# Diagonal-tile attention for the first query tile: 32×32 VectorE transposes and row-tiled probability × value matmuls

A Trainium2 kernel in Tile, reviewed for correctness before it was run.

## The reference

~~~python
import numpy as np
import jax
import jax.numpy as jnp
def _softmax(x, axis=-1):
    return jax.nn.softmax(x, axis=axis)
def _gelu(x):
    return jax.nn.gelu(x, approximate=True)
def _silu(x):
    return jax.nn.silu(x)
def _sigmoid(x):
    return jax.nn.sigmoid(x)
def _layernorm(x, axis=-1, eps=1e-05):
    m = jnp.mean(x, axis=axis, keepdims=True)
    v = jnp.var(x, axis=axis, keepdims=True)
    return (x - m) / jnp.sqrt(v + eps)
def _scatter_add(tgt, idx, src, axis=0):
    return tgt.at[idx].add(src)
def _segment_sum(src, seg, n):
    return jax.ops.segment_sum(src, seg, n)
kernel_name = 'mk_recurrent_d1_jaxref_r8_f6554f'
def setup_inputs(seed: int=0):
    np.random.seed(seed)
    _w = jnp.asarray
    def _L0_attn_setup():
        import jax, jax.numpy as jnp
        import numpy as np
        B, L, D = (2, 256, 256)
        H, G, E = (16, 4, 128)
        KV = H // G
        OUT = D
        key = jax.random.key(seed)
        ks = jax.random.split(key, 12)
        s_in = 1.0 / np.sqrt(D)
        s_o = 1.0 / np.sqrt(H * E)
        return {'x': jax.random.normal(ks[0], (B, L, D), jnp.float32), 'Wq': jax.random.normal(ks[1], (D, H * E), jnp.float32) * s_in, 'bq': jnp.zeros((H * E,), jnp.float32), 'Wk': jax.random.normal(ks[2], (D, KV * E), jnp.float32) * s_in, 'bk': jnp.zeros((KV * E,), jnp.float32), 'Wv': jax.random.normal(ks[3], (D, KV * E), jnp.float32) * s_in, 'bv': jnp.zeros((KV * E,), jnp.float32), 'Wo': jax.random.normal(ks[4], (H * E, OUT), jnp.float32) * s_o, 'bo': jnp.zeros((OUT,), jnp.float32), 'gamma': jnp.ones((OUT,), jnp.float32), 'beta': jnp.zeros((OUT,), jnp.float32)}
    _L0_attn_in = _L0_attn_setup()
    def _L0_ffn_setup():
        import jax, jax.numpy as jnp
        import numpy as np
        HIDDEN = 256
        INTER = 1024
        BATCH, LOCAL_SEQ = (2, 512)
        key = jax.random.key(seed)
        k1, k2, k3 = jax.random.split(key, 3)
        h_shard = jax.random.normal(k1, (BATCH, LOCAL_SEQ, HIDDEN), dtype=jnp.float32)
        w_gate_up = jax.random.normal(k2, (2 * INTER, HIDDEN), dtype=jnp.float32) * 0.02
        w_down = jax.random.normal(k3, (HIDDEN, INTER), dtype=jnp.float32) * 0.02
        return {'h_shard': h_shard, 'w_gate_up': w_gate_up, 'w_down': w_down}
    _L0_ffn_in = _L0_ffn_setup()
    _d = {'L0_attn_x': _L0_attn_in['x'], 'L0_attn_Wq': _L0_attn_in['Wq'], 'L0_attn_bq': _L0_attn_in['bq'], 'L0_attn_Wk': _L0_attn_in['Wk'], 'L0_attn_bk': _L0_attn_in['bk'], 'L0_attn_Wv': _L0_attn_in['Wv'], 'L0_attn_bv': _L0_attn_in['bv'], 'L0_attn_Wo': _L0_attn_in['Wo'], 'L0_attn_bo': _L0_attn_in['bo'], 'L0_attn_gamma': _L0_attn_in['gamma'], 'L0_attn_beta': _L0_attn_in['beta'], 'L0_ffn_w_gate_up': _L0_ffn_in['w_gate_up'], 'L0_ffn_w_down': _L0_ffn_in['w_down']}
    _x0 = _d['L0_attn_x']
    _d['L0_attn_x'] = jax.random.normal(jax.random.fold_in(jax.random.key(seed), 1), (4, 512, 256), dtype=_x0.dtype)
    del _x0
    return _d
def reference(L0_attn_x, L0_attn_Wq, L0_attn_bq, L0_attn_Wk, L0_attn_bk, L0_attn_Wv, L0_attn_bv, L0_attn_Wo, L0_attn_bo, L0_attn_gamma, L0_attn_beta, L0_ffn_w_gate_up, L0_ffn_w_down):
    def _L0_attn_ref(x, Wq, bq, Wk, bk, Wv, bv, Wo, bo, gamma, beta):
        import jax, jax.numpy as jnp
        import numpy as np
        B, L, D = (2, 256, 256)
        H, G, E = (16, 4, 128)
        KV = H // G
        OUT = D
        b, l, _ = x.shape
        Q = (x @ Wq + bq).reshape(b, l, H, E)
        K = (x @ Wk + bk).reshape(b, l, KV, E)
        V = (x @ Wv + bv).reshape(b, l, KV, E)
        K = jnp.broadcast_to(K[:, :, None, :, :], (b, l, G, KV, E)).reshape(b, l, H, E)
        V = jnp.broadcast_to(V[:, :, None, :, :], (b, l, G, KV, E)).reshape(b, l, H, E)
        scores = jnp.einsum('blhe,bmhe->bhlm', Q, K) / np.sqrt(E).astype(np.float32)
        mask = jnp.triu(jnp.ones((l, l), jnp.float32), k=1) * -1000000000.0
        attn = jax.nn.softmax(scores + mask[None, None, :, :], axis=-1)
        ctx = jnp.einsum('bhlm,bmhe->blhe', attn, V).reshape(b, l, H * E)
        y = jax.nn.gelu(ctx @ Wo + bo, approximate=False)
        r = x + y
        mu = jnp.mean(r, axis=-1, keepdims=True)
        var = jnp.var(r, axis=-1, keepdims=True)
        return (r - mu) * jax.lax.rsqrt(var + 1e-05) * gamma + beta
    def _L0_ffn_ref(h_shard, w_gate_up, w_down):
        import jax, jax.numpy as jnp
        import numpy as np
        HIDDEN = 256
        INTER = 1024
        BATCH, LOCAL_SEQ = (2, 512)
        batch, local_seq, hidden = h_shard.shape
        gate_up = jnp.einsum('bsh,oh->bso', h_shard, w_gate_up)
        gate, up = jnp.split(gate_up, 2, axis=-1)
        h = jax.nn.silu(gate) * up
        out = jnp.einsum('bsi,hi->bsh', h, w_down)
        return out
    x = L0_attn_x
    xn = _layernorm(x, axis=-1)
    s = _L0_attn_ref(xn, L0_attn_Wq, L0_attn_bq, L0_attn_Wk, L0_attn_bk, L0_attn_Wv, L0_attn_bv, L0_attn_Wo, L0_attn_bo, L0_attn_gamma, L0_attn_beta)
    g = _silu(_L0_ffn_ref(xn, L0_ffn_w_gate_up, L0_ffn_w_down))
    x = x + s * g
    return x
_drawn_inputs = setup_inputs
def setup_inputs(seed=0):
    import zlib
    import numpy as np
    out = dict(_drawn_inputs(seed))
    spreads = {'L0_attn_bq': (0.0, 0.8),
     'L0_attn_bk': (0.0, 0.8),
     'L0_attn_bv': (0.0, 0.8),
     'L0_attn_bo': (0.0, 0.8),
     'L0_attn_gamma': (1.0, 0.6),
     'L0_attn_beta': (0.0, 0.8)}
    factors = {'L0_attn_Wq': 8.0,
     'L0_attn_Wk': 8.0,
     'L0_attn_Wv': 8.0,
     'L0_attn_Wo': 8.0,
     'L0_ffn_w_gate_up': 2.798}
    for name, (base, spread) in spreads.items():
        noise = np.random.default_rng([zlib.crc32(name.encode()), seed]).standard_normal(out[name].shape)
        drawn = base * np.exp(spread * noise) if base else spread * noise
        out[name] = jnp.asarray(drawn.astype(out[name].dtype))
    for name, factor in factors.items():
        out[name] = (out[name] * factor).astype(out[name].dtype)
    return out
~~~

## The kernel before

This version passed the check below.

~~~python
import math
from contextlib import ExitStack, contextmanager, nullcontext
import concourse.bass as bass
import concourse.tile as tile
from concourse import mybir
from concourse.bass import ds, ts
from concourse.masks import make_identity
from concourse._compat import with_exitstack
F32 = mybir.dt.float32
F32R = mybir.dt.float32r
AF = mybir.ActivationFunctionType
ALU = mybir.AluOpType
PSUM = bass.MemoryType.PSUM
DRAM = bass.MemoryType.DRAM
P = 128
EPS = 1e-5
S = 32
MASK = -1e9
HIGHEST = 3.4028235e38
TUNE = {'a0': 0.119, 'a1': 0.3, 's0': 0.673, 's1': 0.335, 't0': 0.293, 't1': 0.231, 'w0': 0.519, 'w1': 0.5, 'o0': -0.076, 'o1': 0.537, 'gelu_at': (0, 1), 'gelu_pos': 0.0, 'fin_g': 1, 'fin_pos': 0.616, 'gelu_behind': 'ctx', 'qd': (1, 2, 1, 0), 'l0': 0.295, 'l1': 0.095, 'l2': 0.234, 'end': {'tab': -1.229, 'T1': 0.136, 'W1': 0.362, 'T0': 0.1, 'W0': 1.019, 'Ob': 0.072, 'Obs': 0.05, 'O1': 0.6, 'O1s': 0, 'O0': 1.0199999999999998, 'key': 'ctx', 'keyb': 'pT', 'G3': 0.1, 'F3': 0.101, 'Gb': 0.5, 'Fb': 0.65, 'vec': True}}
@with_exitstack
def kernel_body(
    ctx: ExitStack,
    tc: tile.TileContext,
    x: bass.AP,
    wq: bass.AP,
    bqT: bass.AP,
    wk: bass.AP,
    bkT: bass.AP,
    wv: bass.AP,
    bvT: bass.AP,
    wo: bass.AP,
    bo: bass.AP,
    gamma: bass.AP,
    beta: bass.AP,
    wguT: bass.AP,
    wdT: bass.AP,
    out: bass.AP,
):
    nc = tc.nc
    B, L, D = x.shape
    E = bqT.shape[0]
    H = bqT.shape[1]
    KV = bkT.shape[1]
    G = H // KV
    INTER = wdT.shape[0]
    NT = L // P
    ND = D // P
    NI = INTER // P
    assert E == P and L == 512 and KV * E == 512 and G == 4 and ND == 2
    SCALE = 1.0 / math.sqrt(E)
    const = ctx.enter_context(tc.tile_pool(name="const", bufs=1))
    work = ctx.enter_context(tc.tile_pool(name="work", bufs=2))
    psum = ctx.enter_context(tc.tile_pool(name="psum", bufs=2, space=PSUM))
    dram = ctx.enter_context(tc.tile_pool(name="dram", bufs=1, space=DRAM))
    latest = {}
    @contextmanager
    def behind(*keys):
        with ExitStack() as stack:
            for k in keys:
                for ins in latest[k]:
                    stack.enter_context(tc.issue_after(ins.ins))
            yield
    def pair(tag, bufs, name, n=512):
        return work.tile([P, 2, n], F32R, tag=tag, bufs=bufs, name=name)
    def split_psum(dst, src, bias=None):
        hi, lo = dst[:, 0], dst[:, 1]
        if bias is None:
            first = nc.scalar.copy(hi, src)
            second = nc.vector.tensor_tensor(lo, src, hi.bitcast(F32), ALU.subtract)
        else:
            first = nc.scalar.activation(hi, src, AF.Identity, bias=bias)
            second = nc.vector.scalar_tensor_tensor(lo, src, bias, hi.bitcast(F32), ALU.add, ALU.subtract)
        return first, second
    def product(out_ap, lhs, rhs, first, last, **kw):
        nc.tensor.matmul(out_ap, lhs[0], rhs[0], start=first, stop=False, **kw)
        nc.tensor.matmul(out_ap, lhs[0], rhs[1], start=False, stop=False, **kw)
        nc.tensor.matmul(out_ap, lhs[1], rhs[0], start=False, stop=last, **kw)
    mhalf = const.tile([P, NT], F32, name="mhalf")
    nc.gpsimd.memset(mhalf, -0.5)
    warm = const.tile([P, 1], F32, name="warm")
    nc.scalar.activation(warm, mhalf[:, 0:1], AF.Silu)
    def split_sbuf(dst, src, hi_on, lo_on):
        if hi_on is nc.scalar:
            nc.scalar.copy(dst[0], src)
        else:
            hi_on.tensor_scalar(dst[0], src, 1.0, 1.0, ALU.mult, ALU.mult)
        lo_on.tensor_tensor(dst[1], src, dst[0].bitcast(F32), ALU.subtract)
    def load_w(name, views, hi_on=None, lo_on=None):
        st = work.tile([P, 1024], F32, tag="stage", bufs=2, name=f"st_{name}")
        at = 0
        for v in views:
            n = math.prod(v.shape[1:])
            dst = st[:, ds(at, n)]
            if len(v.shape) == 3:
                dst = dst.rearrange("p (a n) -> p a n", a=v.shape[1])
            nc.sync.dma_start(dst, v)
            at += n
        w = work.tile([P, 2, 1024], F32R, tag="w", bufs=10, name=f"w_{name}")
        n = 512
        for k in range(1024 // n):
            split_sbuf(
                (w[:, 0, ts(k, n)], w[:, 1, ts(k, n)]), st[:, ts(k, n)], hi_on or nc.gpsimd, lo_on or nc.gpsimd
            )
        return w
    p_tiles = [const.tile([P, NT, L], F32, name=f"p{k}") for k in range(2)]
    def clear(p, n):
        for t in range(NT - 1):
            nc.gpsimd.memset(p[:, t, ds(n - P + (t + 1) * S, P - (t + 1) * S)], 0.0)
    def load_x(b):
        if b < 2:
            t = work.tile([P, NT, D], F32, tag="xT", bufs=2, name=f"x_{b}")
        else:
            t = p_tiles[0][:, ts(b - 2, 2)].rearrange("p a n -> p (a n)").rearrange("p (t d) -> p t d", d=D)
        if b > 0:
            nc.sync.dma_start(t, x[b].rearrange("(t p) d -> p t d", p=P))
        return t
    gu_v = wguT.rearrange("(c p) (u f) -> c p u f", p=P, u=2)
    wd_v = wdT.rearrange("(f p) n -> p f n", p=P)
    wq_v = wq.rearrange("(c p) (r g e) -> c g p r e", p=P, r=G, g=KV)
    wo_v = wo.rearrange("(r g e) n -> g e r n", r=G, g=KV)
    xs = {0: load_x(0)}
    st_first = work.tile([P, ND, 2, 2, P], F32, tag="stage", bufs=2, name="st_gu0")
    def load_first(f):
        for c in range(ND):
            nc.sync.dma_start(st_first[:, c, :, f], gu_v[c][:, :, ts(f, P)])
    for t in range(0, NT, 2):
        for k in range(2):
            nc.sync.dma_start(xs[0][:, t + k], x[0, ts(t + k, P)])
        load_first(t // 2)
    w_first = work.tile([P, 2, 1024], F32R, tag="w", bufs=10, name="w_gu0")
    def split_first(f, lo_on=None):
        v = w_first.rearrange("p s (c u f n) -> p s c u f n", c=ND, u=2, f=2)
        for c in range(ND):
            split_sbuf((v[:, 0, c, :, f], v[:, 1, c, :, f]), st_first[:, c, :, f], nc.scalar, lo_on or nc.gpsimd)
    ident = const.tile([P, P], F32, name="ident")
    make_identity(nc, ident)
    warm_up = psum.tile([P, P], F32, tag="y0", bufs=1, name="warm_up")
    for _ in range(16):
        nc.tensor.transpose(warm_up, ident, ident)
    mv = const.tile([P, B, NT, 2], F32, name="mv")
    rstd = const.tile([P, B, NT], F32, name="rstd")
    def moments(dst, src, name):
        st = work.tile([P, nc.vector.BN_STATS_DIM], F32, tag="st", bufs=4, name=name)
        nc.vector.bn_stats(st, src)
        nc.vector.bn_aggr(dst, st)
    def inverse_root(dst, var):
        nc.vector.tensor_scalar(dst, var, EPS, 1.0, ALU.add, ALU.mult)
        nc.gpsimd.tensor_tensor(dst, dst, mhalf[:, : dst.shape[1]], ALU.pow)
    def stats(b, t0, t1):
        for t in range(t0, t1):
            moments(mv[:, b, t], xs[b][:, t], f"st_{b}_{t}")
        inverse_root(rstd[:, b, t0:t1], mv[:, b, t0:t1, 1])
    xT_dram = [dram.tile([P, ND, 2, L], F32, tag=f"xT{b}", name=f"xT_dram_{b}") for b in range(B)]
    fin_dram = [dram.tile([P, NT, 3, D], F32, tag=f"fin{b}", name=f"fin_dram_{b}") for b in range(B)]
    def normed(b, t):
        xn = work.tile([P, D], F32, tag="xn", bufs=2, name=f"xn_{b}_{t}")
        nc.vector.tensor_scalar(
            xn, xs[b][:, t], mv[:, b, t, 0:1], rstd[:, b, t : t + 1], ALU.subtract, ALU.mult
        )
        nc.sync.dma_start(fin_dram[b][:, t, 0], xn)
        return xn
    xT = {}
    def transposed(b, t):
        if t == 0:
            xT[b] = [pair("pt", 4, f"xT_{b}_{c}") for c in range(ND)]
        xn = [normed(b, t), normed(b, t + 1)]
        pt = psum.tile([P, ND, 2, P], F32, tag="t", bufs=2, name=f"pxt_{b}_{t}")
        for c in range(ND):
            for k in range(2):
                nc.tensor.transpose(pt[:, c, k], xn[k][:, ts(c, P)], ident)
        for c in range(ND):
            dst = xT[b][c][:, :, ds(t * P, 2 * P)]
            latest["xT"] = split_psum(dst, pt[:, c].rearrange("p k q -> p (k q)"))
        if t + 2 == NT:
            for c in range(ND):
                nc.sync.dma_start(xT_dram[b][:, c], xT[b][c].bitcast(F32))
    def reload(b):
        xT[b] = [pair("xT", 2, f"xT_{b}_{c}_again") for c in range(ND)]
        for c in range(ND):
            nc.sync.dma_start(xT[b][c].bitcast(F32), xT_dram[b][:, c])
    def x_pair(b, c):
        return xT[b][c][:, 0], xT[b][c][:, 1]
    stats(0, 0, 1)
    stats(0, 1, 2)
    stats(0, 2, 3)
    stats(0, 3, 4)
    transposed(0, 0)
    split_first(0)
    transposed(0, 2)
    split_first(1)
    wgu = [w_first]
    mask = const.tile([P, L], F32, name="mask")
    nc.gpsimd.memset(mask, 0.0)
    for r in range(G):
        nc.gpsimd.affine_select(
            out=mask[ts(r, S), ds(L - S, S)],
            in_=mask[ts(r, S), ds(L - S, S)],
            compare_op=ALU.is_ge,
            fill=MASK / SCALE,
            base=0,
            pattern=[[-1, S]],
            channel_multiplier=1,
        )
    for s in range(1, 4):
        with behind("xT"):
            wgu.append(
                load_w(
                    f"gu{s}",
                    [gu_v[c][:, :, ts(s, 256)] for c in range(ND)],
                    nc.scalar,
                    nc.gpsimd if s == 2 else nc.vector,
                )
            )
    for b in range(1, B):
        xs[b] = load_x(b)
    wd = [load_w(f"d{s}", [wd_v[:, ts(s, 4)]]) for s in range(2)]
    bq_sb = const.tile([P, H], F32, name="bq_sb")
    bk_sb = const.tile([P, KV], F32, name="bk_sb")
    bv_sb = const.tile([P, KV], F32, name="bv_sb")
    bo_sb = const.tile([P, D], F32, name="bo_sb")
    gb_sb = work.tile([P, 2, D], F32, tag="q0", bufs=2, name="gb_sb")
    gamma_sb, beta_sb = gb_sb[:, 0], gb_sb[:, 1]
    nc.sync.dma_start(gamma_sb, gamma.partition_broadcast(P))
    nc.sync.dma_start(beta_sb, beta.partition_broadcast(P))
    nc.sync.dma_start(bk_sb, bkT)
    nc.sync.dma_start(bq_sb, bqT)
    nc.sync.dma_start(bv_sb, bvT)
    nc.sync.dma_start(bo_sb, bo.partition_broadcast(P))
    ff_tags = [("s", 2), ("s", 2), ("t", 2), ("t", 2), ("mm", 1), ("c", 1)]
    def h_tiles(b):
        if b % 2 == 0 or b + 1 == B:
            for k in range(2 if b % 2 == 0 else 1):
                t = work.tile([P, G, 2, L], F32R, tag="q", bufs=2, name=f"hq_{b}_{k}")
                yield from (t[:, r] for r in range(G))
        else:
            yield from (pair("k", 4, f"hk_{b}_{k}") for k in range(4))
        if b % 2:
            yield from (pair("v", 5, f"hv_{b}_{k}") for k in range(4))
    n_ff = 0
    places = None
    inner = {}
    def gate_up(b, f):
        nonlocal n_ff, places
        ps = []
        w = wgu[f // 2]
        for u in range(2):
            tags = ff_tags if b + 1 < B else ff_tags[:4]
            tag, bufs = tags[n_ff % len(tags)]
            n_ff += 1
            ps.append(psum.tile([P, L], F32, tag=tag, bufs=bufs, name=f"pg_{b}_{f}_{u}"))
        parts = 2 if (b, f) == (0, 0) else 1
        n = L // parts
        for m in range(parts):
            for u in range(2):
                for c in range(ND):
                    at = c * 512 + u * 256 + (f % 2) * P
                    hi, lo = x_pair(b, c)
                    product(
                        ps[u][:, ts(m, n)],
                        (w[:, 0, ds(at, P)], w[:, 1, ds(at, P)]),
                        (hi[:, ts(m, n)], lo[:, ts(m, n)]),
                        m == 0 and c == 0,
                        c == ND - 1,
                        skip_group_check=parts > 1,
                    )
        h = work.tile([P, L], F32, tag="ctx", bufs=2, name=f"h_{b}_{f}")
        nc.scalar.activation(h, ps[0], AF.Silu)
        nc.vector.tensor_tensor(h, h, ps[1], ALU.mult)
        if f == 0:
            places = h_tiles(b)
        hT = next(places)
        nc.scalar.copy(hT[:, 0], h)
        nc.vector.tensor_tensor(hT[:, 1], h, hT[:, 0].bitcast(F32), ALU.subtract)
        inner[b, f] = hT
    def down(b, t):
        pd = psum.tile([P, D], F32, tag=f"y{t % 2}", bufs=1, name=f"pd_{b}_{t}")
        for f in range(NI):
            hT = inner[b, f][:, :, ts(t, P)]
            w = wd[f // 4][:, :, ts(f % 4, D)]
            product(pd, (hT[:, 0], hT[:, 1]), (w[:, 0], w[:, 1]), f == 0, f == NI - 1)
        g = work.tile([P, 3, D], F32, tag="gate", bufs=2, name=f"gate_{b}_{t}")
        latest.setdefault("gate", []).append(nc.scalar.activation(g[:, 0], pd, AF.Silu))
        eng = nc.gpsimd if b + 1 < B else nc.vector
        eng.tensor_tensor(g[:, 1], g[:, 0], gamma_sb, ALU.mult)
        eng.tensor_tensor(g[:, 2], g[:, 0], beta_sb, ALU.mult)
        eng.tensor_tensor(g[:, 2], g[:, 2], xs[b][:, t], ALU.add)
        nc.sync.dma_start(fin_dram[b][:, t, 1:], g[:, 1:])
    kT, vv, qT, probs, pT, ctxT = {}, {}, {}, {}, {}, {}
    wqs, wos = {}, {}
    q0, k0 = {}, {}
    banks = ["mm", "c"]
    def free_bank():
        banks.append(banks.pop(0))
        return banks[-1]
    def whole(dst, t):
        nc.gpsimd.tensor_tensor(dst, t[:, 0].bitcast(F32), t[:, 1].bitcast(F32), ALU.add)
    def keys(b, g):
        pk = psum.tile([P, L], F32, tag=free_bank(), bufs=1, name=f"pk_{b}_{g}")
        for c in range(ND):
            at = c * 512 + g * E
            product(pk, (wk_sb[:, 0, ds(at, E)], wk_sb[:, 1, ds(at, E)]), x_pair(b, c), c == 0, c == ND - 1)
        k = pair("k", 4, f"kT_{b}_{g}")
        split_psum(k, pk, bk_sb[:, g : g + 1])
        kT[b, g] = k
        k0[b, g] = work.tile([P, P], F32, tag="k0", bufs=2, name=f"k0_{b}_{g}")
        whole(k0[b, g], k[:, :, :P])
    def values(b, t):
        pv = psum.tile([P, KV * E], F32, tag=free_bank(), bufs=1, name=f"pv_{b}_{t}")
        for c in range(ND):
            xp = x_pair(b, c)
            product(
                pv,
                (xp[0][:, ts(t, P)], xp[1][:, ts(t, P)]),
                (wv_sb[:, 0, ts(c, 512)], wv_sb[:, 1, ts(c, 512)]),
                c == 0,
                c == ND - 1,
            )
        v = pair("v", 5, f"v_{b}_{t}")
        split_psum(v, pv)
        vv[b, t] = v
    def queries(b, g, r):
        h = r * KV + g
        pq = psum.tile([P, L], F32, tag=free_bank(), bufs=1, name=f"pq_{b}_{h}")
        w = wqs[g]
        for c in range(ND):
            at = c * 512 + r * E
            product(pq, (w[:, 0, ds(at, E)], w[:, 1, ds(at, E)]), x_pair(b, c), c == 0, c == ND - 1)
        if r == 0:
            qT[b, g] = work.tile([P, 2, L // S, G, S], F32R, tag="q", bufs=2, name=f"qT_{b}_{g}")
            q0[b, g] = work.tile([P, NT, G, S], F32, tag="q0", bufs=2, name=f"q0_{b}_{g}")
        q = qT[b, g][:, :, :, r]
        split_psum(q, pq.rearrange("p (t n) -> p t n", n=S), bq_sb[:, h : h + 1])
        whole(q0[b, g][:, :, r], q[:, :, :NT])
    def scores(b, g, i, t):
        n = (i + 1) * P
        seen = i * P + (t + 1) * S
        k = kT[b, g]
        if t == 0:
            if (b, g, i) in steps[-3:]:
                p = work.tile([P, NT, n], F32, tag="w", bufs=10, name=f"p_{b}_{g}_{i}")
                clear(p, n)
            else:
                p = p_tiles[steps.index((b, g, i)) % 2][:, :, L - n :]
            least = work.tile([P, NT], F32, tag="least", bufs=3, name=f"least_{b}_{g}_{i}")
            total = work.tile([P, NT], F32, tag="total", bufs=3, name=f"total_{b}_{g}_{i}")
            probs[b, g, i] = p, least, total
        p, least, total = probs[b, g, i]
        r = t
        ps = psum.tile([P, L], F32, tag="s", bufs=2, name=f"ps_{b}_{g}_{i}_{t}")
        if i == 0:
            q = q0[b, g][:, t].rearrange("p r n -> p (r n)")
            nc.tensor.matmul(ps[:, :seen], q, k0[b, g][:, :seen], start=True, stop=True)
        else:
            q = qT[b, g][:, :, i * NT + t].rearrange("p s r n -> p s (r n)")
            product(
                ps[:, :seen],
                (q[:, 0], q[:, 1]),
                (k[:, 0, :seen], k[:, 1, :seen]),
                True,
                True,
            )
        pr = p[:, t, :seen]
        nc.vector.tensor_tensor_reduce(
            pr,
            ps[:, :seen],
            mask[:, L - seen :],
            scale=-SCALE,
            scalar=HIGHEST,
            op0=ALU.add,
            op1=ALU.min,
            accum_out=least[:, r : r + 1],
        )
        with behind("gate") if (b, g, i) == (0, 0, 0) else nullcontext():
            exp = nc.scalar.activation(
                pr,
                pr,
                AF.Exp,
                bias=least[:, r : r + 1],
                scale=-1.0,
                accum_out=total[:, r : r + 1],
            )
        if r == 0:
            latest["exp"] = []
        latest["exp"].append(exp)
        if (b, g) == (B - 1, KV - 1):
            latest[f"exp{i}"] = latest["exp"]
        latest["dve"] = [nc.vector.reciprocal(total[:, r : r + 1], total[:, r : r + 1])]
        latest["pool"] = [nc.gpsimd.tensor_scalar(pr, pr, total[:, r : r + 1], 1.0, ALU.mult, ALU.mult)]
    def transposed_probs(b, g, i, j):
        p = probs[b, g, i][0]
        pt = psum.tile([P, G, NT, S], F32, tag="t", bufs=2, name=f"pt_{b}_{g}_{i}_{j}")
        for t in range(NT):
            nc.tensor.transpose(pt[:, :, t], p[:, t, ts(j, P)], ident)
        t = pair("pt", 4, f"pT_{b}_{g}_{i}_{j}")
        latest["pT"] = split_psum(t, pt.rearrange("p r t n -> p (r t n)"))[:1]
        pT[b, g, i, j] = t
    def weighted(b, g, i, j):
        if j == 0:
            tag = "mm" if (b, g, i) == steps[-1] else "c"
            ctxT[b, g, i] = psum.tile([P, G * P], F32, tag=tag, bufs=1, name=f"pc_{b}_{g}_{i}")
        pc = ctxT[b, g, i]
        t = pT.pop((b, g, i, j))
        v = vv[b, j][:, :, ts(g, E)]
        product(pc, (v[:, 0], v[:, 1]), (t[:, 0], t[:, 1]), j == 0, j == i)
        if j == i:
            c = pair("stage" if (b, g, i) == steps[-1] else "ctx", 2, f"ctxT_{b}_{g}_{i}")
            latest["ctx"] = split_psum(c, pc, bv_sb[:, g : g + 1])[:1]
            ctxT[b, g, i] = c
    acc, ys = {}, {}
    mv2 = const.tile([P, B, NT, 2], F32, name="mv2")
    def projected(b, g, i, r):
        first = g == 0 and r == 0 and i < 2
        if first:
            acc[b, i] = psum.tile([P, 2, D], F32, tag=f"y{i}", bufs=1, name=f"py_{b}_{i}")
        py = acc[b, i % 2][:, i // 2]
        c = ctxT[b, g, i]
        product(
            py,
            (c[:, 0, ts(r, P)], c[:, 1, ts(r, P)]),
            (wos[g][:, 0, ts(r, D)], wos[g][:, 1, ts(r, D)]),
            first,
            g == KV - 1 and r == G - 1,
            skip_group_check=True,
        )
        if g == KV - 1 and r == G - 1:
            if b not in ys:
                ys[b] = work.tile([P, NT, D], F32, tag="stage", bufs=2, name=f"y_{b}")
            nc.vector.tensor_tensor(ys[b][:, i], py, bo_sb, ALU.add)
    def activated(b, tiles):
        t0, t1 = min(tiles), max(tiles) + 1
        nc.scalar.activation(ys[b][:, t0:t1], ys[b][:, t0:t1], AF.Gelu)
    fin = {}
    def load_fin(b, t, tag="gate"):
        fin[b, t] = work.tile([P, 3, D], F32, tag=tag, bufs=2, name=f"fin_{b}_{t}")
        nc.sync.dma_start(fin[b, t], fin_dram[b][:, t])
    def finished(b, t, last):
        y = ys[b][:, t]
        f = fin.pop((b, t))
        (nc.vector if last else nc.gpsimd).tensor_tensor(y, y, f[:, 0], ALU.add)
        moments(mv2[:, b, t], y, f"st2_{b}_{t}")
        rs = work.tile([P, 1], F32, tag="rs2", name=f"rs2_{b}_{t}")
        inverse_root(rs, mv2[:, b, t, 1:2])
        nc.vector.scalar_tensor_tensor(y, y, mv2[:, b, t, 0:1], f[:, 1], ALU.subtract, ALU.mult)
        nc.vector.scalar_tensor_tensor(y, y, rs, f[:, 2], ALU.mult, ALU.add)
        nc.sync.dma_start(out[b].rearrange("(t p) d -> t p d", p=P)[t], y)
    for b in range(1, B):
        with behind("xT"):
            stats(b, 0, NT)
    wk_sb = load_w("k", [wk.rearrange("(c p) n -> p c n", p=P)])
    wv_sb = load_w("v", [wv.rearrange("(c p) n -> p c n", p=P)])
    def load_group(g, half=None):
        if half != 1:
            wqs[g] = load_w(f"q{g}", [wq_v[c, g] for c in range(ND)])
        if half != 0:
            wos[g] = load_w(f"o{g}", [wo_v[g]])
    load_group(0)
    steps = []
    for b in range(B):
        for g in range(KV):
            order = range(NT)
            if (b, g) == (B - 1, KV - 1):
                order = reversed(order)
            steps += [(b, g, i) for i in order]
    for b in range(B):
        for f in range(NI):
            gate_up(b, f)
            if b > 0 and f < NT:
                down(b - 1, f)
            if b + 1 < B:
                if f in (3, 5):
                    transposed(b + 1, f - 3)
                if b + 2 == B and f == NI - 1:
                    reload(0)
            elif f == 1:
                keys(0, 0)
            elif f < 2:
                pass
            elif f < 6:
                queries(0, 0, f - 2)
            elif f == 6:
                values(0, 0)
            else:
                keys(0, 1)
    for t in range(NT):
        down(B - 1, t)
    for p in p_tiles:
        clear(p, L)
    for r in range(G):
        scores(0, 0, 0, r)
        if r > 1:
            keys(0, r)
    values(0, 1)
    banks = ["mm"]
    load_group(1)
    def ahead(b, g, n):
        if g == 0 and n + 1 < NT and (b, n) != (0, 0):
            yield values, (b, n + 1)
        dist = TUNE.get("qd", (1, 1, 1, 1))
        mine = range(sum(dist[:n]), sum(dist[: n + 1]))
        if g + 1 < KV:
            for r in mine:
                yield queries, (b, g + 1, r)
        elif b + 1 < B:
            if n == 0:
                reload(b + 1)
            yield keys, (b + 1, n)
            for r in mine:
                yield queries, (b + 1, 0, r)
            if n == NT - 1:
                yield values, (b + 1, 0)
    def load_group_behind(g, half):
        with behind("pool"):
            load_group(g, half)
    def finished_behind(b, t):
        with behind("pool", "dve"):
            finished(b, t, False)
    def activated_behind(b, tiles):
        with behind(TUNE.get("gelu_behind", "ctx")):
            activated(b, tiles)
    for s, (b, g, i) in enumerate(steps[:-2]):
        n = s % NT
        chunks = []
        for m, (f, a) in enumerate(ahead(b, g, n)):
            pos = TUNE.get("a0", 0.01) + TUNE.get("a1", 0.3) * m
            chunks.append((min(pos, -1.0) if f is queries and n == NT - 1 else pos, f, a))
        for r in range(G):
            if s + 4 < len(steps):
                chunks.append((TUNE.get("s0", 0.05) + TUNE.get("s1", 0.17) * r, scores, steps[s + 1] + (r,)))
            elif s + 4 == len(steps):
                for m in range(1, 4):
                    chunks.append((TUNE.get("l0", 0.05) + TUNE.get("l1", 0.17) * r + TUNE.get("l2", 0.1) * m, scores, steps[s + m] + (r,)))
        for j in range(i + 1):
            chunks.append((TUNE.get("t0", 0.2) + TUNE.get("t1", 0.4) * j / (i + 1), transposed_probs, (b, g, i, j)))
            chunks.append((TUNE.get("w0", 0.45) + TUNE.get("w1", 0.5) * j / (i + 1), weighted, (b, g, i, j)))
        if s > 0:
            for r in range(G):
                chunks.append((TUNE.get("o0", 0.1) + TUNE.get("o1", 0.12) * r, projected, steps[s - 1] + (r,)))
        if b > 0:
            if (g, n) == TUNE.get("gelu_at", (0, NT - 1)):
                chunks.append((TUNE.get("gelu_pos", 0.0), activated_behind, (b - 1, range(NT))))
                chunks.append((0.2, load_fin, (b - 1, 0)))
            elif g == TUNE.get("fin_g", 1):
                if n + 1 < NT:
                    chunks.append((0.2, load_fin, (b - 1, n + 1)))
                chunks.append((TUNE.get("fin_pos", 0.7), finished_behind, (b - 1, n)))
        if b == 0 and g + 2 < KV and n in (1, 2):
            chunks.append((0.9, load_group_behind, (g + 2, n - 1)))
        for _, f, a in sorted(chunks, key=lambda c: c[0]):
            f(*a)
    third, before, s1, s0 = steps[-4:]
    for m, st in enumerate((third, before, s1, s0)):
        load_fin(B - 1, st[2], ("gate", "xT")[m // 2])
    def table():
        with behind(*(f"exp{i}" for i in range(NT))):
            nc.scalar.activation(warm, mhalf[:, 0:1], AF.Gelu)
    def activated_last(t, key):
        with behind(key):
            activated(B - 1, [t])
    E_ = TUNE.get("end", {})
    chunks = [(E_.get("tab", -1.0), table, ())]
    for j in range(s1[2] + 1):
        chunks.append((E_.get("T1", 0.0), transposed_probs, s1 + (j,)))
        chunks.append((E_.get("W1", 0.3), weighted, s1 + (j,)))
    for j in range(s0[2] + 1):
        chunks.append((E_.get("T0", 0.1), transposed_probs, s0 + (j,)))
        chunks.append((E_.get("W0", 0.4), weighted, s0 + (j,)))
    for r in range(G):
        chunks.append((E_.get("Ob", 0.2) + E_.get("Obs", 0.05) * r, projected, before + (r,)))
        chunks.append((E_.get("O1", 0.6) + E_.get("O1s", 0.0) * r, projected, s1 + (r,)))
        chunks.append((E_.get("O0", 0.7), projected, s0 + (r,)))
    key = E_.get("key", "exp0")
    chunks.append((E_.get("G3", 0.15), activated_last, (third[2], key)))
    chunks.append((E_.get("F3", 0.16), finished, (B - 1, third[2], False)))
    chunks.append((E_.get("Gb", 0.5), activated_last, (before[2], E_.get("keyb", "exp0"))))
    chunks.append((E_.get("Fb", 0.65), finished, (B - 1, before[2], False)))
    for _, f, a in sorted(chunks, key=lambda c: c[0]):
        f(*a)
    for _, _, t in (s1, s0):
        activated(B - 1, [t])
        finished(B - 1, t, E_.get("vec", True) or t == s0[2])
def kernel(
    L0_attn_x,
    L0_attn_Wq,
    L0_attn_bq,
    L0_attn_Wk,
    L0_attn_bk,
    L0_attn_Wv,
    L0_attn_bv,
    L0_attn_Wo,
    L0_attn_bo,
    L0_attn_gamma,
    L0_attn_beta,
    L0_ffn_w_gate_up,
    L0_ffn_w_down,
):
    import numpy as _np
    import concourse.bacc as _bacc
    from concourse.bass_utils import run_bass_kernel_spmd as _run
    given = {
        "x": L0_attn_x,
        "wq": L0_attn_Wq,
        "bqT": _np.asarray(L0_attn_bq).reshape(-1, P).T,
        "wk": L0_attn_Wk,
        "bkT": _np.asarray(L0_attn_bk).reshape(-1, P).T,
        "wv": L0_attn_Wv,
        "bvT": _np.asarray(L0_attn_bv).reshape(-1, P).T,
        "wo": L0_attn_Wo,
        "bo": L0_attn_bo,
        "gamma": L0_attn_gamma,
        "beta": L0_attn_beta,
        "wguT": _np.asarray(L0_ffn_w_gate_up).T,
        "wdT": _np.asarray(L0_ffn_w_down).T,
    }
    nc = _bacc.Bacc("TRN2", target_bir_lowering=False, num_devices=1, dynamic_dma_scratch_size=1024)
    arrays, args = {}, []
    for name, a in given.items():
        a = _np.ascontiguousarray(a)
        arrays[f"in_{name}_dram"] = a
        args.append(
            nc.dram_tensor(f"in_{name}_dram", a.shape, mybir.dt.from_np(a.dtype), kind="ExternalInput").ap()
        )
    shape = arrays["in_x_dram"].shape
    args.append(nc.dram_tensor("out_0_dram", shape, F32, kind="ExternalOutput").ap())
    with tile.TileContext(nc, schedule_with_timeline_sim=True) as tc:
        kernel_body(tc, *args)
    r = _run(nc, [arrays], core_ids=[0])
    return r.results[0]["out_0_dram"]
~~~

## The change

For the first query tile (`i == 0`), only the lower triangle of 32×32 probability blocks is nonzero, so the change stops treating it as full 128-key work. VectorE transposes the blocks in place of the TensorE transposes. Four heads then run as four 32-row TensorE tiles, each accumulating in its own PSUM bank. The first 128 value rows go through DRAM and come back replicated on each 32-partition group, so every head has its keys on its own rows. The last three steps keep the old path.

~~~diff
--- before.py
+++ after.py
@@ -318,8 +318,16 @@
             )
         v = pair("v", 5, f"v_{b}_{t}")
         split_psum(v, pv)
         vv[b, t] = v
+        if t == 0:
+            nc.sync.dma_start(v_dram[b].rearrange("g p s e -> p s g e"), v.bitcast(F32).rearrange("p s (g e) -> p s g e", g=KV))
+    def values_beside(b, g):
+        vr[b, g] = work.tile([P, P // S, 2, E], F32R, tag="pt", bufs=4, name=f"vr_{b}_{g}")
+        for r in range(G):
+            nc.sync.dma_start(vr[b, g][ts(r, S)].bitcast(F32), v_dram[b][g].rearrange("(c k) s e -> k c s e", k=S))
+    vr = {}
+    v_dram = [dram.tile([KV, P, 2, E], F32, tag=f"v{b}", name=f"v_dram_{b}") for b in range(B)]
     def queries(b, g, r):
         h = r * KV + g
         pq = psum.tile([P, L], F32, tag=free_bank(), bufs=1, name=f"pq_{b}_{h}")
         w = wqs[g]
@@ -388,15 +396,53 @@
         latest["dve"] = [nc.vector.reciprocal(total[:, r : r + 1], total[:, r : r + 1])]
         latest["pool"] = [nc.gpsimd.tensor_scalar(pr, pr, total[:, r : r + 1], 1.0, ALU.mult, ALU.mult)]
     def transposed_probs(b, g, i, j):
         p = probs[b, g, i][0]
+        if i == 0 and (b, g, i) not in steps[-3:]:
+            u = p_tiles[steps.index((b, g, i)) % 2][:, :, :P]
+            for t in range(NT):
+                nc.vector.transpose(
+                    u.rearrange("p c (t q) -> p c t q", q=S)[:, : t + 1, t],
+                    p[:, t, : (t + 1) * S].rearrange("p (c k) -> p c k", k=S),
+                )
+            t = pair("pt", 4, f"pT_{b}_{g}_{i}_{j}")
+            hi, lo = (t[:, k].rearrange("p (c n) -> p c n", c=NT) for k in range(2))
+            nc.scalar.copy(hi, u)
+            nc.vector.tensor_tensor(lo, u, hi.bitcast(F32), ALU.subtract)
+            pT[b, g, i, j] = t
+            return
         pt = psum.tile([P, G, NT, S], F32, tag="t", bufs=2, name=f"pt_{b}_{g}_{i}_{j}")
         for t in range(NT):
             nc.tensor.transpose(pt[:, :, t], p[:, t, ts(j, P)], ident)
         t = pair("pt", 4, f"pT_{b}_{g}_{i}_{j}")
         latest["pT"] = split_psum(t, pt.rearrange("p r t n -> p (r t n)"))[:1]
         pT[b, g, i, j] = t
     def weighted(b, g, i, j):
+        if i == 0 and (b, g, i) not in steps[-3:]:
+            tags = [("c", 1), ("t", 2), ("t", 2), ("mm", 1)]
+            pcs = [
+                psum.tile([P, P], F32, tag=tag, bufs=bufs, name=f"pc_{b}_{g}_{i}_{r}") for r, (tag, bufs) in enumerate(tags)
+            ]
+            t = pT.pop((b, g, i, j)).rearrange("p k (c n) -> p k c n", c=NT)
+            v = vr[b, g]
+            for c in range(NT):
+                at = ds(c * S, P - c * S)
+                for a, d in ((0, 0), (0, 1), (1, 0)):
+                    for r in range(G):
+                        nc.tensor.matmul(
+                            pcs[r][:, at],
+                            v[ts(r, S), c, a],
+                            t[ts(r, S), d, c, at],
+                            start=c == 0 and a == d,
+                            stop=c == NT - 1 and a == 1,
+                            skip_group_check=True,
+                            tile_position=(r * S, 0),
+                        )
+            c = pair("ctx", 2, f"ctxT_{b}_{g}_{i}")
+            for r in range(G):
+                latest["ctx"] = split_psum(c[:, :, ts(r, P)], pcs[r], bv_sb[:, g : g + 1])[:1]
+            ctxT[b, g, i] = c
+            return
         if j == 0:
             tag = "mm" if (b, g, i) == steps[-1] else "c"
             ctxT[b, g, i] = psum.tile([P, G * P], F32, tag=tag, bufs=1, name=f"pc_{b}_{g}_{i}")
         pc = ctxT[b, g, i]
@@ -517,11 +563,16 @@
             finished(b, t, False)
     def activated_behind(b, tiles):
         with behind(TUNE.get("gelu_behind", "ctx")):
             activated(b, tiles)
+    values_beside(0, 0)
     for s, (b, g, i) in enumerate(steps[:-2]):
         n = s % NT
         chunks = []
+        if n == 2 and b * KV + g + 1 < B * KV:
+            chunks.append((0.9, values_beside, divmod(b * KV + g + 1, KV)) if g + 1 < KV else (0.9, lambda: None, ()))
+        if n == 0 and g == 0 and b > 0:
+            values_beside(b, 0)
         for m, (f, a) in enumerate(ahead(b, g, n)):
             pos = TUNE.get("a0", 0.01) + TUNE.get("a1", 0.3) * m
             chunks.append((min(pos, -1.0) if f is queries and n == NT - 1 else pos, f, a))
         for r in range(G):
~~~

## The check

The check is the build for the chip, then a run in the instruction-level simulator with its race detector on. The run must end, and the outputs must be finite and agree with the reference within bounds. The ways it can end:

A. it passes
B. a data race: two accesses to the same memory (SBUF, PSUM or DRAM) that nothing orders, a PSUM bank conflict among them
C. a semaphore race: a wait that different increments can meet, or an increment or clear that is not ordered with a wait and can change what the wait sees
D. deadlock or hang: instructions wait on each other for ever, whether the build finds the cycle, the simulator stops, or the run times out
E. NaN or inf turns up in an output or on the way
F. wrong values: finite, but they differ from the reference by more than the check allows
G. a read of memory that was never written or still holds another tile's data, or an access out of bounds
H. the build refuses the kernel: no space, an operand or instruction that the hardware rules do not allow, or a check of the builder such as low-precision accumulation
I. the chip stops the program with an error

## The review, before the run

**Layout and mathematics.** Probabilities sit as `p[(r,q), t, (c,k)]`. A 32×32 block transpose keeps its partition group, so `u[(r,k), c, (t,q)]` is right for `c <= t`. `vr` loads `"(c k) s e -> k c s e"` onto each `ts(r, S)`, so the contraction is over `k` within row group `r`. `at = ds(c * S, P - c * S)` keeps only columns with `t >= c`. The pairs `(0,0),(0,1),(1,0)` reproduce `product`. The result lands in `c[:, :, ts(r, P)]`, exactly what `projected` reads. Safe.

**Unwritten or stale bytes.** `u` is columns 0..127 of a `p_tiles` entry. Every affected step index is `4*(b*KV+g)`, which is even, so it is always `p_tiles[0]`. `x_2` and `x_3` filled that whole tile. The copies to `hi` and `lo` read stale but finite x values where `t < c`, and no matmul reads those columns.

The `i == 0` probabilities use columns 384..511 and `i == 2` uses 128..511, so neither overlaps `u`. `(3,3,3)` takes the whole tile later and rewrites columns 0..127.

**PSUM.** The four accumulators take tags `c`, `t`, `t`, `mm`, each one bank. Concurrent row tiles therefore never share a bank. By the Trainium skill's page on PSUM, a first matmul clears the written bits of its bank. Each bank holds one group whose start matmul (`c == 0 and a == d`) covers all 128 columns. Later matmuls only accumulate on columns already written, and stop comes at `c == 3, a == 1`. Evacuation by `split_psum` is tracked per tile.

**Slots.** `vr` is 4·2·128·4 = 4 KiB per partition, the same as a `pt` pair, so space does not grow. When prefetched (for every group but a batch's first), it holds one of four `pt` slots from step `n == 2` to the next group's first `weighted`. During that `i == 3` three slots remain. The four transposes come at .293, .351, .409 and .466, and the first `weighted` at .519.

The fourth pair must wait for that first `weighted`. It needs only pair 0 and bank `c`, so the wait resolves. `vr[3,3]` is loaded and never read, which only costs a slot until its DMAs land. `t` and `mm` are released by evacuations that do not depend on the new accumulators.

**DMA order.** `values(b,0)` precedes `values_beside(b,·)` in every case: before the loop for b = 0, and in the previous step for later b. The round trip uses tracked DRAM tiles, as `xT_dram` already does. Loading F32R bytes through `bitcast(F32)` also has a precedent in `reload`. Four DMAs filling one tile is like `load_w`.

**Engine rules.** Row positions 0, 32, 64 and 96 match the operands' start partitions, with output from partition 0 and M = 128. The skill's TensorE page allows this and measures four row tiles at K = 32. The VectorE inputs all start at partition 0. `hi` and `lo` are views of one pair with shape [P, 4, 128], equal to `u`.

**Ordering keys.** `latest["ctx"]` is refreshed in the new path. `latest["pT"]` is not, but its late use follows steps that take the old path.

**Least trusted place.** The store `v_dram[b].rearrange("g p s e -> p s g e")` is written with four dimensions on both sides, while every earlier DMA has at most three. On the DRAM side, p (stride 256) and s (stride 128, count 2) merge, leaving three dimensions. On the SBUF side, s, g and e are one contiguous run of 1024. Each side alone fits three dimensions. A builder that insists on one common shape would need 128×2×4×128 and could refuse it. The float32r row tiles and the strided three-dimensional transposes are a smaller build risk. Neither has a precedent in this kernel.

Chances: A 56%, B 4%, C 1%, D 6%, E 1%, F 5%, G 3%, H 23%, I 1%.

Forecast: A

## The result

The version passed the check. It also gave the right result on a Trainium2 chip.

## An earlier try

An earlier version of this change deadlocked:

~~~text
DeadlockException: Deadlock detected!
Tile xT_0_0_again_1150 (needed by I-1152, InstDMACopy from kernel.py::181) is waiting for a slot of tag 'xT' of pool 'work' (bufs=2); all of that tag's slots are held by x_0_72, x_1_215.
Tile xT_1_1_410 (needed by I-424, InstTensorCopy from kernel.py::69) is waiting for a slot of tag 'pt' of pool 'work' (bufs=3); all of that tag's slots are held by xT_0_0_135, xT_0_1_136, xT_1_0_409.
Tile pg_0_7_0_501 (needed by I-503, InstMatmult from kernel.py::76) is waiting for a slot of tag 't' of pool 'psum' (bufs=2); all of that tag's slots are held by pxt_1_0_417, pxt_1_2_471.
Tile xn_2_2_781 (needed by I-782, InstTensorScalarPtr from kernel.py::158) is waiting for a slot of tag 'xn' of pool 'work' (bufs=2); all of that tag's slots are held by xn_2_0_726, xn_2_1_729.
Tile pd_0_2_642 (needed by I-643, InstMatmult from kernel.py::76) is waiting for a slot of tag 'y0' of pool 'psum' (bufs=1); all of that tag's slots are held by pd_0_0_540.
Tile pg_1_3_0_673 (needed by I-675, InstMatmult from kernel.py::76) is waiting for a slot of tag 'mm' of pool 'psum' (bufs=1); all of that tag's slots are held by pg_1_0_0_520.
[cut]
~~~

From that version to this one:

~~~diff
--- before.py
+++ after.py
@@ -163,7 +163,7 @@
     xT = {}
     def transposed(b, t):
         if t == 0:
-            xT[b] = [pair("pt", 3, f"xT_{b}_{c}") for c in range(ND)]
+            xT[b] = [pair("pt", 4, f"xT_{b}_{c}") for c in range(ND)]
         xn = [normed(b, t), normed(b, t + 1)]
         pt = psum.tile([P, ND, 2, P], F32, tag="t", bufs=2, name=f"pxt_{b}_{t}")
         for c in range(ND):
@@ -322,7 +322,7 @@
         if t == 0:
             nc.sync.dma_start(v_dram[b].rearrange("g p s e -> p s g e"), v.bitcast(F32).rearrange("p s (g e) -> p s g e", g=KV))
     def values_beside(b, g):
-        vr[b, g] = work.tile([P, P // S, 2, E], F32R, tag="vr", bufs=1, name=f"vr_{b}_{g}")
+        vr[b, g] = work.tile([P, P // S, 2, E], F32R, tag="pt", bufs=4, name=f"vr_{b}_{g}")
         for r in range(G):
             nc.sync.dma_start(vr[b, g][ts(r, S)].bitcast(F32), v_dram[b][g].rearrange("(c k) s e -> k c s e", k=S))
     vr = {}
@@ -404,7 +404,7 @@
                     u.rearrange("p c (t q) -> p c t q", q=S)[:, : t + 1, t],
                     p[:, t, : (t + 1) * S].rearrange("p (c k) -> p c k", k=S),
                 )
-            t = pair("pt", 3, f"pT_{b}_{g}_{i}_{j}")
+            t = pair("pt", 4, f"pT_{b}_{g}_{i}_{j}")
             hi, lo = (t[:, k].rearrange("p (c n) -> p c n", c=NT) for k in range(2))
             nc.scalar.copy(hi, u)
             nc.vector.tensor_tensor(lo, u, hi.bitcast(F32), ALU.subtract)
@@ -413,7 +413,7 @@
         pt = psum.tile([P, G, NT, S], F32, tag="t", bufs=2, name=f"pt_{b}_{g}_{i}_{j}")
         for t in range(NT):
             nc.tensor.transpose(pt[:, :, t], p[:, t, ts(j, P)], ident)
-        t = pair("pt", 3, f"pT_{b}_{g}_{i}_{j}")
+        t = pair("pt", 4, f"pT_{b}_{g}_{i}_{j}")
         latest["pT"] = split_psum(t, pt.rearrange("p r t n -> p (r t n)"))[:1]
         pT[b, g, i, j] = t
     def weighted(b, g, i, j):
~~~

## Which parts matter

Each of these was run through the same check:

- the change without its part at lines 392 to 392 (from `pt = psum.tile([P, G, NT, S], F32, tag="t", bufs=2, name=f"pt_{b}_{g}_`) of the kernel before: gave wrong values ("output 0 (4, 512, 256): relative error 1.517e-01 (under 2e-2 is asked for); farthest at (1, 47, 88): 11.417872428894043 for -0.40176141262054443")
- the change without its part at lines 399 to 399 (from `if j == 0:`) of the kernel before: gave wrong values ("output 0 (4, 512, 256): relative error 1.774e-01 (under 2e-2 is asked for); farthest at (0, 75, 149): 7.449796199798584 for -3.784010887145996")

## Why

The probability layout and its consumer changed together, and two partial runs show that each needs the other. Without the part at line 392, `transposed_probs` keeps the old layout, with 128 keys on partitions, while `weighted` reads 32-row groups as heads. The result was wrong values, relative error 1.517e-01. Without the part at line 399, the old `weighted` multiplies head-grouped blocks by ordinary value rows, with error 1.774e-01. The farthest elements, (1, 47, 88) and (0, 75, 149), are rows below 128, the query tile that the change touches.

**Slots of `pt`.** The earlier try gave `pt` three slots and `vr` its own tag. The code first writes `xT_0_0` and `xT_0_1`, and `gate_up(0, f)` reads them up to f = 7. After `gate_up(0, 3)`, `transposed(1, 0)` needs two more pairs.

With three slots, `xT_1_1` waited for a slot of `xT_0`, which is free only after `gate_up(0, 7)`, later in the code. There `n_ff` is 14, and 14 % 6 = 2 selects tag `t`. `pg_0_7_0` therefore waited for a `t` bank held by `pxt_1_0` and `pxt_1_2`. `pxt_1_0` could not be released until its second half was evacuated into `xT_1_1`, which closes the cycle.

This version restores `bufs=4`, so both batches' pairs fit. `vr` borrows a slot of the same size, 4 KiB per partition. Its first use, `values_beside(0, 0)`, stands after every reader of those pairs. A prefetched `vr` leaves three slots for the `i == 3` step, whose fourth pair waits for the first `weighted` to free a slot. The two edits (slot count, `vr` tag) were not run separately.

**Scratch `u`.** It is columns 0 to 127 of `p_tiles[0]`, because each affected step index is a multiple of four. The source `p` is columns 384 to 511, so the transposes never overlap their input. The zeros that `clear(p, L)` puts in the diagonal area survive, since they lie in the last 128 columns.

The blocks with `t < c` are not written by the transposes. They hold finite bytes, since `x_2` and `x_3` filled the whole tile, and `at = ds(c * S, P - c * S)` keeps the matmuls away from them. Letting the matmuls cover all 128 columns for every `c` would add those bytes to the context (not run).

**Accumulation.** Each head has its own bank from tags `c`, `t`, `t`, `mm`. `start=c == 0 and a == d` is true only for the first of twelve matmuls of a head, and that one covers all 128 columns. A start on each `c` would clear the bank's written bits and overwrite partial sums (not run). The Trainium skill's page "PSUM — Partial Sum Buffer" says that row tiles writing one bank and quadrant together collide, so two heads in flight together in one bank would risk that error (not run).

**Value rows.** `values(b, 0)` precedes `values_beside(b, 0)` in the code for every batch, and Tile orders the store and the loads through the DRAM tile. The pass also shows that the builder accepts the four-dimensional store into `v_dram`.

The evidence does not isolate the stale columns, the start flags or the bank choice; for these the code and the passing runs, in the simulator and on the chip, are all there is.

## On a chip

The version also gave the right result on a Trainium2 chip, so the row tiles into four banks and the DRAM round trip held there as well. This rests on the stated result; how often the chip run was repeated, and whether the change is faster, rests on nothing shown.

## The review in hindsight

The forecast was right. The deciding steps were the layout trace from `p` through `u` to `ts(r, S)` contraction, and the check that unwritten blocks of `u` are finite and outside `at`. The two partial runs agree with the layout trace.

The place given least trust, the four-dimensional store into `v_dram`, was accepted by the build. The doubt was reasonable, since no earlier DMA in the kernel had that form, and the review itself reduced each side to at most three dimensions.

There is one real gap. The slot section counts `pt` only in the attention loop. It does not count the preparation phase, where `xT` of two batches fills all four slots, and so does not say that `values_beside(0, 0)` comes after their last readers. The earlier try deadlocked in exactly that phase with three slots. The conclusion stands because this version keeps four, but the count belonged in the review.

## What to carry to other kernels

When a new buffer shares a tag, or a tag loses a slot to make room, count that tag in every phase that uses it; here three slots deadlocked in the preparation phase, far from the new code. A change to an on-chip layout must be traced through producer and consumer together, since either half alone gave finite wrong values. For concurrent row tiles whose outputs share quadrants, check that each accumulates in its own PSUM bank and that only its first matmul there has the start.
